# A change to a kernel

A Trainium2 kernel in Tile. Each change is traced through the code before it is run; then its result is given, and at the end why.

## The inputs

From the reference program:

~~~python
kernel_name = 'mk_sandwich_d1_jaxref_r4_da72ca'
_drawn_inputs = setup_inputs
def setup_inputs(seed: int=0):
    np.random.seed(seed)
    _w = jnp.asarray
    def _L0_attn_setup():
        import jax, jax.numpy as jnp
        import numpy as np
        DIM = 256
        DIM_HEAD = 64
        HEADS = DIM // DIM_HEAD
        B, N = (2, 512)
        LN_EPS = 1e-05
        RMS_EPS = 1e-08
        def _rmsnorm(x, gamma):
            d = x.shape[-1]
            norm = jnp.linalg.norm(x, axis=-1, keepdims=True) * d ** (-0.5)
            return x / jnp.maximum(norm, RMS_EPS) * gamma
        def _layernorm(x, gamma, beta):
            mu = jnp.mean(x, axis=-1, keepdims=True)
            var = jnp.var(x, axis=-1, keepdims=True)
            return (x - mu) * jax.lax.rsqrt(var + LN_EPS) * gamma + beta
        key = jax.random.key(seed)
        ks = jax.random.split(key, 8)
        s = DIM ** (-0.5)
        return {'x': jax.random.normal(ks[0], (B, N, DIM), dtype=jnp.float32), 'ln_gamma': jnp.ones((DIM,), jnp.float32), 'ln_beta': jnp.zeros((DIM,), jnp.float32), 'q_gamma': jnp.ones((DIM_HEAD,), jnp.float32), 'k_gamma': jnp.ones((DIM_HEAD,), jnp.float32), 'w_q': jax.random.normal(ks[1], (DIM, DIM), jnp.float32) * s, 'w_k': jax.random.normal(ks[2], (DIM, DIM), jnp.float32) * s, 'w_v': jax.random.normal(ks[3], (DIM, DIM), jnp.float32) * s, 'w_o': jax.random.normal(ks[4], (DIM, DIM), jnp.float32) * s, 'b_o': jnp.zeros((DIM,), jnp.float32)}
    _L0_attn_in = _L0_attn_setup()
    def _L0_ffn_setup():
        import jax, jax.numpy as jnp
        import numpy as np
        B, S, H, E = (2, 2048, 256, 8)
        SCALE = 0.5
        key = jax.random.key(seed)
        k1, k2 = jax.random.split(key)
        x = jax.random.normal(k1, (B, S, H), dtype=jnp.float32)
        gate_w = jax.random.normal(k2, (E, H), dtype=jnp.float32) * 0.02
        coeff = SCALE * (1.0 + 0.05 * jnp.arange(E, dtype=jnp.float32))
        expert_w = coeff[:, None, None] * jnp.eye(H, dtype=jnp.float32)
        return {'x': x, 'gate_w': gate_w, 'expert_w': expert_w}
    _L0_ffn_in = _L0_ffn_setup()
    _d = {'L0_attn_x': _L0_attn_in['x'], 'L0_attn_ln_gamma': _L0_attn_in['ln_gamma'], 'L0_attn_ln_beta': _L0_attn_in['ln_beta'], 'L0_attn_q_gamma': _L0_attn_in['q_gamma'], 'L0_attn_k_gamma': _L0_attn_in['k_gamma'], 'L0_attn_w_q': _L0_attn_in['w_q'], 'L0_attn_w_k': _L0_attn_in['w_k'], 'L0_attn_w_v': _L0_attn_in['w_v'], 'L0_attn_w_o': _L0_attn_in['w_o'], 'L0_attn_b_o': _L0_attn_in['b_o'], 'L0_ffn_gate_w': _L0_ffn_in['gate_w'], 'L0_ffn_expert_w': _L0_ffn_in['expert_w']}
    _x0 = _d['L0_attn_x']
    _d['L0_attn_x'] = jax.random.normal(jax.random.fold_in(jax.random.key(seed), 1), (2, 2048, 256), dtype=_x0.dtype)
    del _x0
    return _d
def setup_inputs(seed=0):
    import zlib
    import numpy as np
    out = dict(_drawn_inputs(seed))
    spreads = {'L0_attn_ln_gamma': (1.0, 0.2),
     'L0_attn_ln_beta': (0.0, 0.1),
     'L0_attn_q_gamma': (1.0, 0.2),
     'L0_attn_k_gamma': (1.0, 0.2),
     'L0_attn_b_o': (0.0, 0.1)}
    factors = {}
    for name, (base, spread) in spreads.items():
        noise = np.random.default_rng([zlib.crc32(name.encode()), seed]).standard_normal(out[name].shape)
        drawn = base * np.exp(spread * noise) if base else spread * noise
        out[name] = jnp.asarray(drawn.astype(out[name].dtype))
    for name, factor in factors.items():
        out[name] = (out[name] * factor).astype(out[name].dtype)
    return out
~~~

## The kernel

This version passes the check below. Parts that the changes do not touch are left out, as marked.

~~~python
from contextlib import ExitStack
from typing import NamedTuple
import concourse.bass as bass
import concourse.tile as tile
from concourse import mybir
from concourse.masks import make_identity, make_upper_triangular
from concourse._compat import with_exitstack
F32 = mybir.dt.float32
I32 = mybir.dt.int32
U32 = mybir.dt.uint32
AF = mybir.ActivationFunctionType
ALU = mybir.AluOpType
AX = mybir.AxisListType
LN_EPS = 1e-5
RMS_EPS = 1e-8
GAMMA_MAX = 5.0
RAISE = 1 / 16
@with_exitstack
def kernel_body(
    ctx: ExitStack,
    tc: tile.TileContext,
    x: bass.AP,
# ... lines 23 to 34 left out
):
    nc = tc.nc
    P = 128
    B, N, D = x.shape
    E = gate_w.shape[0]
    DH = q_gamma.shape[0]
    H = D // DH
    NCH = D // P
    NT = N // P
    NTT = B * NT
    KB = 512
    NKB = N // KB
    QT4 = KB // P
    XG = 4
    HP = P // DH
    const = ctx.enter_context(tc.tile_pool(name="const", bufs=1))
    store = ctx.enter_context(tc.tile_pool(name="store", bufs=1))
# ... lines 52 to 54 left out
    def load_x(g, pool, tag="xg", bufs=2):
        if pool:
            xs[g] = pool.tile([P, XG, D], F32, tag=tag, name=f"x{g}", bufs=bufs)
        elif g not in xs:
            xs[g] = xs[g - 2]
        nc.sync.dma_start(
            out=xs[g],
            in_=x_f[g * XG * P : (g + 1) * XG * P, :].rearrange("(c p) d -> p c d", p=P),
        )
    def x_tile(t):
        return xs[t // XG][:, t % XG, :]
    gq_all = const.tile([P, DH], F32, tag="gq_all", name="gq_all")
    gk_all = const.tile([P, DH], F32, tag="gk_all", name="gk_all")
    early = ctx.enter_context(ExitStack())
    raw = early.enter_context(tc.tile_pool(name="raw_w", bufs=3))
    rows_ln = raw.tile([2 * NCH, P], F32, tag="rows_ln", name="rows_ln", bufs=1)
# ... lines 71 to 75 left out
    def load_raw(raw, src, name, eng=nc.scalar):
        w = raw.tile([P, NCH, D], F32, tag="wraw", name=name)
        eng.dma_start(out=w, in_=src.rearrange("(c p) i -> p c i", p=P))
        return w
    xs[1] = store.tile([P, XG, D], F32, tag="xg1", name="x1")
# ... lines 81 to 83 left out
    ident = const.tile([P, P], F32, tag="ident", name="ident")
    make_identity(nc, ident)
    eps = const.tile([P, 1], F32, tag="eps", name="eps")
    nc.gpsimd.memset(eps, LN_EPS)
    mhalf = const.tile([P, 2 * H], F32, tag="mhalf", name="mhalf")
    nc.gpsimd.memset(mhalf, -0.5)
    half = const.tile([P, 1], F32, tag="half", name="half")
    nc.gpsimd.memset(half, 0.5)
    raised = const.tile([P, 1], F32, tag="raised", name="raised")
    nc.gpsimd.memset(raised, RAISE)
    ones = const.tile([P, DH], F32, tag="ones", name="ones")
    nc.gpsimd.memset(ones, 1.0)
    eidx = const.tile([P, E], F32, tag="eidx", name="eidx")
    for e in range(E):
        nc.gpsimd.memset(eidx[:, e : e + 1], float(e - E))
    g_q = const.tile([P, 1], F32, tag="g_q", name="g_q")
    g_k = const.tile([P, 1], F32, tag="g_k", name="g_k")
# ... lines 101 to 103 left out
    bo = const.tile([P, D], F32, tag="bo", name="bo")
    nc.gpsimd.dma_start(out=bo, in_=b_o.partition_broadcast(P))
    gate_raw = const.tile([E, D], F32, tag="gate_raw", name="gate_raw")
    nc.gpsimd.dma_start(out=gate_raw, in_=gate_w)
    gqk = const.tile([P, DH], F32, tag="gqk", name="gqk")
    nc.vector.tensor_tensor(gqk, gq_all, gk_all, ALU.mult)
    gqk2 = const.tile([P, DH], F32, tag="gqk2", name="gqk2")
    nc.vector.tensor_tensor(gqk2, gqk, gqk, ALU.mult)
    gmx2 = const.tile([P, 1], F32, tag="gmx2", name="gmx2")
    nc.vector.tensor_reduce(gmx2, gqk2, AX.X, ALU.max)
    bounded = const.tile([P, 1], I32, tag="bounded", name="bounded")
    nc.vector.tensor_scalar(bounded, gmx2, GAMMA_MAX**2, None, ALU.is_le)
    bound = const.tile([P, 1], F32, tag="bound", name="bound")
    nc.gpsimd.tensor_tensor(bound, gmx2, half, ALU.pow)
    nbound = const.tile([P, 1], F32, tag="nbound", name="nbound")
    nc.gpsimd.tensor_scalar(nbound, bound, -(DH**0.5), None, ALU.mult)
    psum_w = early.enter_context(
        tc.tile_pool(name="psum_w", bufs=2, space=bass.MemoryType.PSUM)
    )
    def turn_identity(dst, n):
        for _ in range(n):
            nc.tensor.transpose(dst, ident, ident)
    idle = psum_w.tile([P, P], F32, tag="idle", name="idle", bufs=1)
    turn_identity(idle, 12)
    pt = psum_w.tile([P, 2 * NCH], F32, tag="ps_ln", name="pt_ln", bufs=1)
    nc.tensor.transpose(pt, rows_ln, ident[: 2 * NCH, : 2 * NCH])
    cols_ln = const.tile([P, 2 * NCH], F32, tag="cols_ln", name="cols_ln")
    nc.vector.tensor_copy(cols_ln, pt)
    g_ln, b_ln = cols_ln[:, :NCH], cols_ln[:, NCH:]
    dif = const.tile([P, NCH], F32, tag="dif", name="dif")
# ... lines 134 to 136 left out
    share = const.tile([P, NCH, P], F32, tag="share", name="share")
# ... lines 138 to 141 left out
    off = const.tile([E, 1], F32, tag="off", name="off")
    gate_c = const.tile([E, D], F32, tag="gate_c", name="gate_c")
    DG = D + E
    wqkT = const.tile([P, NCH, 2, D], F32, tag="wqkT", name="wqkT")
    wvT = const.tile([P, NCH, DG], F32, tag="wvT", name="wvT")
    woT = const.tile([P, NCH, DG], F32, tag="woT", name="woT")
    gateT = const.tile([P, NCH, E], F32, tag="gateT", name="gateT")
    bias_o = const.tile([P, DG], F32, tag="bias_o", name="bias_o")
    def turn_weight(w, pt, dst, copy=nc.vector.tensor_copy):
        for ic in range(NCH):
            for oc in range(NCH):
                nc.tensor.transpose(
                    pt[:, ic * NCH + oc, :], w[:, oc, ic * P : (ic + 1) * P], ident
                )
        copy(dst, pt.rearrange("p (i o) c -> p i (o c)", i=NCH))
# ... lines 157 to 160 left out
    ):
        pt = psum_w.tile([P, KB // P, P], F32, tag="ps_w", name=name)
# ... lines 163 to 165 left out
    def turn_gate(pt):
        nc.scalar.activation(gate_c, gate_raw, AF.Copy, scale=-1.0 / D, accum_out=off)
        nc.scalar.activation(gate_c, gate_raw, AF.Identity, bias=off)
        for ic in range(NCH):
            nc.tensor.transpose(
                pt[:, ic, :E], gate_c[:, ic * P : (ic + 1) * P], ident[:E, :E]
            )
        nc.scalar.copy(gateT, pt[:, :NCH, :E])
        nc.scalar.copy(wvT[:, :, D:], pt[:, :NCH, :E])
    def add_shares(w, ps):
        n = w.shape[-1]
        for c in range(NCH):
            nc.tensor.matmul(
                ps[:, :n], share[:, c, :], w[:, c, :], start=(c == 0), stop=(c == NCH - 1)
            )
        for c in range(NCH):
            nc.vector.scalar_tensor_tensor(
                w[:, c, :], w[:, c, :], g_ln[:, c : c + 1], ps[:, :n], ALU.mult, ALU.add
            )
    wqk2 = wqkT.rearrange("p c a d -> p c (a d)")
    def turn_outputs(w, ps, turned):
        pt = four(ps("pt_wo"))
        for ic in range(NCH):
# ... lines 189 to 220 left out
        nc.vector.tensor_copy(bias_o[:, D:], pb[:, :E])
    def four(ps):
        return ps.rearrange("p (a c) -> p a c", c=P)
    def choose(small, pg, t, pick=None):
        top = small.tile([P, 1], F32, tag="top", name=f"top{t}")
        nc.vector.tensor_reduce(top, pg, AX.X, ALU.max)
        tied = small.tile([P, E], F32, tag="tied", name=f"tied{t}")
        nc.vector.scalar_tensor_tensor(tied, pg, top, eidx, ALU.is_equal, ALU.mult)
        first = small.tile([P, 1], F32, tag="first", name=f"first{t}")
        nc.vector.tensor_reduce(first, tied, AX.X, ALU.min)
        if pick is None:
            pick = small.tile([P, E], F32, tag="pick", name=f"pick{t}")
        nc.vector.tensor_scalar(pick, eidx, first, None, ALU.is_equal)
        return pick
    def bounded_path():
        psum = path.enter_context(
            tc.tile_pool(name="psum_b", bufs=1, space=bass.MemoryType.PSUM)
        )
        raw = path.enter_context(tc.tile_pool(name="raw_b", bufs=2))
        load_x(1, None)
        wo_raw = load_raw(raw, w_o, "wo_raw", nc.sync)
        small = path.enter_context(tc.tile_pool(name="small_b", bufs=8))
        kv = path.enter_context(tc.tile_pool(name="kv", bufs=2))
# ... lines 244 to 253 left out
        wk = path.enter_context(tc.tile_pool(name="wk", bufs=2))
        route = path.enter_context(tc.tile_pool(name="route", bufs=1))
        dram = path.enter_context(
            tc.tile_pool(name="dram", bufs=1, space=bass.MemoryType.DRAM)
        )
        weTd = dram.tile([E, P, NCH, D], F32, tag="weTd", name="weTd")
        g_q8 = route.tile([P, 1], F32, tag="g_q8", name="g_q8")
        before = route.tile([P, P], F32, tag="before", name="before")
        allones = route.tile([P, P], F32, tag="allones", name="allones")
        col = route.tile([P, P], F32, tag="col", name="col")
        col128 = route.tile([P, NT + E], F32, tag="col128", name="col128")
        token = route.tile([P, NT], F32, tag="token", name="token")
        roots = route.tile([P, NTT], F32, tag="roots", name="roots")
        def weights():
            yield
            add_shares(wqk2, ps_m("shares_qk"))
            yield
            add_shares(wvT[:, :, :D], ps_m("shares_v"))
            turn_gate(four(ps_m("pt_gate")))
            yield
        def scale_g():
            nc.gpsimd.tensor_scalar(g_q8, g_q, DH**-0.5, None, ALU.mult)
            yield
        def turn_rest():
            turned = wk.tile([P, NCH, P], F32, tag="f", name="turned")
            turn_outputs(wo_raw, ps_m, turned)
            yield
        def tables():
            make_upper_triangular(nc, before, 1.0, diag=False)
            nc.gpsimd.memset(allones, 1.0)
            for r, step, per_partition in ((col, 1, 0), (col128, P, 0), (token, P, 1)):
                nc.gpsimd.iota(
                    r,
                    [[step, r.shape[-1]]],
                    base=0,
                    channel_multiplier=per_partition,
                    allow_small_or_imprecise_dtypes=True,
                )
            yield
        def ps_m(name):
            return psum.tile([P, KB], F32, tag="ps_m", name=name, bufs=3)
        def ps_s(name):
            return psum.tile([P, HP, KB], F32, tag="ps_s", name=name, bufs=2)
# ... lines 297 to 305 left out
        def later(*args, **kw):
            return Next(*args, later=True, **kw)
        def rsqrt(dst, src, scale, shift, op):
            n = src.shape[-1]
            t = small.tile([P, 2 * H], F32, tag="rs_t", name="rs_t")
            nc.vector.tensor_scalar(t[:, :n], src, scale, shift, ALU.mult, op)
            nc.gpsimd.tensor_tensor(dst, t[:, :n], mhalf[:, :n], ALU.pow)
        def moments(src, name):
            st = small.tile([P, nc.vector.BN_STATS_DIM], F32, tag="st", name=f"st_{name}")
            nc.vector.bn_stats(st, src)
            mv = small.tile([P, nc.vector.BN_AGGR_DIM], F32, tag="mv", name=f"mv_{name}")
            nc.vector.bn_aggr(mv, st)
            rs = small.tile([P, 1], F32, tag="rs", name=f"rs_{name}")
            return mv, rs
        def norm(src, name, shift=None, give=""):
            mv, rs = moments(src, name)
            if shift is None:
                shift = small.tile([P, 1], F32, tag="shift", name=f"shift_{name}")
# ... lines 324 to 326 left out
            else:
                yield then("ACT", 0.2, give=give)
                sd = small.tile([P, 1], F32, tag="sd", name=f"sd_{name}")
# ... lines 330 to 334 left out
        def norm_on_act(dst, src, name):
            a = small.tile([P, 4], F32, tag="onact", name=f"onact_{name}")
# ... lines 337 to 339 left out
            sq = wk.tile([P, 2 * D], F32, tag="sq", name=f"sq_{name}", bufs=1)
# ... lines 341 to 343 left out
            rs = small.tile([P, 1], F32, tag="rs", name=f"rs_{name}")
            nc.vector.reciprocal(rs, sd)
            yield then("ACT", 0.2)
            shift = small.tile([P, 1], F32, tag="shift", name=f"shift_{name}")
            nc.scalar.activation(shift, less, AF.Copy, scale=rs)
            return rs, shift
        class Batch:
            def __init__(self, b):
                self.b = b
                self.QT = [None] * NKB
                self.done = set()
                self.KT = kv.tile([P, NCH, N], F32, tag="KT", name=f"KT{b}")
                self.V = kv.tile([P, NT, DG], F32, tag="V", name=f"V{b}")
        def project(bt, t):
# ... lines 358 to 363 left out
            xn = wk.tile([P, D], F32, tag="xn", name=f"xn_{n}")
# ... lines 365 to 371 left out
            xnT = wk.tile([P, NCH, P], F32, tag="xnT", name=f"xnT_{n}")
# ... lines 373 to 397 left out
            qk = wk.tile([P, 2 * D], F32, tag="qk", name=f"qk_{n}", bufs=4)
            nc.scalar.copy(qk, pqk)
            nc.scalar.copy(bt.V[:, t, :], pv[:, :DG])
            sq = wk.tile([P, 2 * D], F32, tag="sq", name=f"sq_{n}", bufs=1)
            nc.scalar.activation(sq, qk, AF.Square)
            yield
            ss = small.tile([P, 2 * H], F32, tag="ss", name=f"ss_{n}")
# ... lines 405 to 407 left out
            rn = small.tile([P, 2 * H], F32, tag="rn", name=f"rn_{n}")
# ... lines 409 to 422 left out
            if bt.QT[qb] is None:
                bt.QT[qb] = kv.tile([P, NCH, KB], F32, tag="QT", name=f"QT{n}", bufs=NKB + 1)
# ... lines 425 to 435 left out
        def expert_weights(e):
            w = load_raw(raw, expert_w[e], f"we_raw{e}")
            yield
            yield
            wt = raw.tile([P, NCH, D], F32, tag="wraw", name=f"weT{e}")
            turn_weight(w, four(ps_m(f"pt_we{e}")), wt)
            for c in range(NCH):
                own = wt[:, c, c * P : (c + 1) * P]
                nc.vector.tensor_tensor(own, own, ident, ALU.add)
            nc.sync.dma_start(out=weTd[e], in_=wt)
            yield
# ... lines 447 to 450 left out
        def more_room():
            for i in range(2):
                acc = wk.tile([P, HP, KB], F32, tag="acc", name=f"rows{i}", bufs=2)
                rows.extend(acc[:, r, i : i + D] for r in range(HP) for i in range(0, KB, D))
            p = wk.tile([P, HP, KB], F32, tag="p", name="spare", bufs=5)
            spare.extend(p[:, r, i : i + D] for r in range(HP) for i in range(0, KB, D))
            have["f"] += len(spare)
            KT = batches[-1].KT
# ... lines 459 to 463 left out
        def load_experts():
            nonlocal weD
            v = kv.tile([P, NT, DG], F32, tag="V", name="ring").rearrange("p t d -> p (t d)")
            ring.extend(
                v[:, i * KB : (i + 1) * KB].rearrange("p (c d) -> p c d", d=D)
                for i in range(NT // NCH)
            )
            xg = wk.tile([P, 6, D], F32, tag="rows", name="rows", bufs=1)
            rows.extend(xg[:, i, :] for i in range(6))
            weD = kv.tile([P, NCH, E, D], F32, tag="KT", name="weD")
            for e in range(E):
                nc.sync.dma_start(out=weD[:, :, e, :], in_=weTd[e])
            yield
        class Group:
            def __init__(self, name, n):
                self.name, self.T, self.S, self.met = name, n, n + E - 1, 0
                self.left = self.S
                self.written = 0.0
                self.picks = route.tile([P, n, E], F32, tag=f"picks{name}", name=f"picks{name}")
                self.pos = route.tile([P, n], U32, tag=f"pos{name}", name=f"pos{name}")
                self.src = route.tile([P, self.S], U32, tag=f"src{name}", name=f"src{name}")
                self.exp = route.tile([P, self.S], I32, tag=f"exp{name}", name=f"exp{name}")
                self.away = route.tile([P, n], F32, tag=f"away{name}", name=f"away{name}")
                rows = dict(x2=n * P, x2n=n * P, fn=self.S * P)
                for k, v in rows.items():
                    setattr(self, k, dram.tile([v, D], F32, tag=k + name, name=k + name))
        def order(gr):
            T, S, n = gr.T, gr.S, gr.name
            ps = ps_m(f"rank{n}")
            picks = gr.picks.rearrange("p t e -> p (t e)")
            nc.tensor.matmul(ps[:, : T * E], before, picks, start=True, stop=True)
            nc.tensor.matmul(ps[:, P : P + T * E], allones, picks, start=True, stop=True)
            rank = ps[:, : T * E].rearrange("p (t e) -> p t e", e=E)
            count = ps[:, P : P + T * E].rearrange("p (t e) -> p t e", e=E)
            def te(name):
                return wk.tile([P, NT, E], F32, tag="te", name=f"{name}{n}", bufs=3)[:, :T, :]
            upto = te("count")
            nc.vector.tensor_copy(upto, count)
            k = 1
            while k < T:
                more = te(f"upto{k}_")
                nc.vector.tensor_copy(more[:, :k, :], upto[:, :k, :])
                nc.vector.tensor_tensor(
# ... lines 507 to 510 left out
            over = wk.tile([P, E, NT], F32, tag="over", name=f"over{n}", bufs=1)[:, :, :T]
            nc.vector.tensor_tensor(
                over,
                upto[:, T - 1, :].unsqueeze(2).to_broadcast([P, E, T]),
                col128[:, :T].unsqueeze(1).to_broadcast([P, E, T]),
                ALU.is_gt,
            )
            tiles = small.tile([P, E], F32, tag="tiles", name=f"tiles{n}")
            nc.vector.tensor_reduce(tiles, over, AX.X, ALU.add)
            end = tiles
            k = 1
            while k < E:
                more = small.tile([P, E], F32, tag="tiles", name=f"end{k}_{n}")
# ... lines 524 to 527 left out
            start = small.tile([P, E], F32, tag="start", name=f"start{n}")
            nc.vector.tensor_tensor(start, end, tiles, ALU.subtract)
            w = te("w")
            nc.vector.tensor_tensor(w, upto, count, ALU.subtract)
            nc.vector.tensor_tensor(w, w, rank, ALU.add)
            nc.vector.scalar_tensor_tensor(
                w, start.unsqueeze(1).to_broadcast([P, T, E]), float(P), w, ALU.mult, ALU.add
            )
            nc.vector.tensor_tensor(w, w, gr.picks, ALU.mult)
            pos = small.tile([P, NT], F32, tag="pos", name=f"posf{n}", bufs=1)[:, :T]
            nc.vector.tensor_reduce(pos, w, AX.X, ALU.add)
            nc.vector.tensor_copy(gr.pos, pos)
            yield
            sl = wk.tile([P, NT + E, E - 1], F32, tag="over", name=f"sl{n}", bufs=1)[:, :S, :]
            nc.vector.tensor_tensor(
                sl,
                end[:, : E - 1].unsqueeze(1).to_broadcast([P, S, E - 1]),
                col[:, :S].unsqueeze(2).to_broadcast([P, S, E - 1]),
                ALU.is_le,
            )
            exp = small.tile([P, NT + E], F32, tag="exp", name=f"expf{n}", bufs=1)[:, :S]
            nc.vector.tensor_reduce(exp, sl, AX.X, ALU.add)
            nc.vector.tensor_copy(gr.exp, exp)
            ge = wk.tile([P, NT, NT + E], F32, tag="ge", name=f"ge{n}", bufs=1)[:, :T, : S + 1]
            nc.vector.tensor_tensor(
                ge,
                pos.unsqueeze(2).to_broadcast([P, T, S + 1]),
                col128[:, : S + 1].unsqueeze(1).to_broadcast([P, T, S + 1]),
                ALU.is_ge,
            )
            tile_1 = small.tile([P, NT], F32, tag="t1", name=f"t1{n}", bufs=1)[:, :T]
            nc.vector.tensor_reduce(tile_1, ge, AX.X, ALU.add)
            row = small.tile([P, NT], F32, tag="row", name=f"row{n}", bufs=1)[:, :T]
            nc.vector.tensor_scalar(row, tile_1, -float(P), float(P), ALU.mult, ALU.add)
            nc.vector.tensor_tensor(row, row, pos, ALU.add)
            ids = wk.tile([P, NT, NT + E], F32, tag="ids", name=f"ids{n}", bufs=1)[:, :T, :S]
            nc.vector.tensor_tensor(ids, ge[:, :, :S], ge[:, :, 1:], ALU.subtract)
            nc.vector.tensor_tensor(
                ids, ids, token[:, :T].unsqueeze(2).to_broadcast([P, T, S]), ALU.mult
            )
            inrow = []
            for t in range(0, T, QT4):
                eq = wk.tile([P, 2 * D], F32, tag="qk", name=f"inrow{n}_{t}", bufs=4)
                inrow.append(eq.rearrange("p (t d) -> p t d", d=P))
                nc.vector.tensor_tensor(
                    inrow[-1],
                    row[:, t : t + QT4].unsqueeze(2).to_broadcast([P, QT4, P]),
                    col.unsqueeze(1).to_broadcast([P, QT4, P]),
                    ALU.is_equal,
                )
            yield
            ps = ps_m(f"src{n}")
            for t in range(T):
                nc.tensor.matmul(
                    ps[:, :S],
                    inrow[t // QT4][:, t % QT4, :],
                    ids[:, t, :],
                    start=(t == 0),
                    stop=(t == T - 1),
                )
            nc.vector.tensor_copy(gr.src, ps[:, :S])
            at = now + 1 - gr.pace
            for j in range(S):
                at += 0.34 if at >= len(steps) // PAIR + lead else gr.pace
                g = opens(early(places(gr, j)), Next("POOL", 1.3), 0, lambda: 0.0 if ring and rows else None)
                queue.append((at, g))
            for t in range(T):
                at += 0.5 if at >= len(steps) // PAIR + lead else 1
                g = opens(early(collect(gr, t)), Next("POOL", 1.3), 3, lambda: None if gr.left else gr.written)
                queue.append((at + 4, g))
            queue.sort(key=lambda q: q[0])
            yield
        def places(gr, j):
            n = f"{gr.name}{j}"
            assert ring and rows, "a tile of places with no room"
            w, xg = ring.pop(0), rows.pop(0)
            nc.gpsimd.indirect_dma_start(
                out=xg,
                out_offset=None,
                in_=gr.x2n[:, :],
                in_offset=bass.IndirectOffsetOnAxis(ap=gr.src[:, j : j + 1], axis=0),
                bounds_check=gr.T * P - 1,
                oob_is_err=False,
            )
            e = nc.values_load(
                gr.exp[0:1, j : j + 1],
                engines=[mybir.EngineType.SP],
                min_val=0,
                max_val=E - 1,
            )
            nc.sync.dma_start(
                out=w, in_=weTd[bass.ds(e, 1)].rearrange("e p c d -> p (e c) d")
            )
            yield later("PE", 0.3, 3.0, take="mx")
            if attending and gr.pace == 1:
                yield later("PE", 0.3, take="mx", give="mx")
            pt = ps_m(f"pt_g{n}")
            for c in range(NCH):
                nc.tensor.transpose(
                    pt[:, c * P : (c + 1) * P], xg[:, c * P : (c + 1) * P], ident
                )
            yield then("ACT", 0.4)
            xT = wk.tile([P, NCH, P], F32, tag="xT", name=f"xT{n}", bufs=4)
            nc.scalar.copy(xT, pt[:, :D].rearrange("p (c n) -> p c n", n=P))
            rows.append(xg)
            yield later("PE", 0.9, take="mf", give="m")
            pe = ps_m(f"pe{n}")[:, :D]
            for c in range(NCH):
                nc.tensor.matmul(
                    pe, xT[:, c, :], w[:, c, :], start=(c == 0), stop=(c == NCH - 1)
                )
            ring.append(w)
            f = spare.pop() if spare else None
            own = f is None
            if own:
                f = wk.tile([P, D], F32, tag="fl", name=f"f{n}", bufs=5)
            yield then("ACT", 1.5 if j % 3 == 0 else 0.4, give="x")
            if attending or j % 3:
                nc.scalar.copy(f, pe)
                yield then("DVE", 0.7, give="m")
                scale, shift = yield from norm(f, f"f{n}")
            else:
                scale, shift = yield from norm_on_act(f, pe, f"f{n}")
            yield later("ACT", 0.6)
            nc.scalar.activation(f, f, AF.Identity, bias=shift, scale=scale)
            nc.sync.dma_start(out=gr.fn[j * P : (j + 1) * P, :], in_=f)
            gr.left -= 1
            gr.written = max(gr.written, clock + 2.5)
            yield later("", 0.0, 2.5)
            if not own:
                spare.append(f)
            yield later("", 0.0, give="f")
        free = []
        def collect(gr, t):
            n = f"{gr.name}{t}"
            if attending:
                z = wk.tile([P, 2 * D], F32, tag="fg", name=f"fg{n}")
            else:
                if not free:
                    qt = kv.tile([P, NCH, KB], F32, tag="QT", name=f"fg{n}", bufs=NKB + 1)
                    free.extend(qt[:, c, :] for c in range(NCH))
                z = free.pop(0)
            o, x2 = z[:, :D], z[:, D:]
            nc.gpsimd.indirect_dma_start(
                out=o,
                out_offset=None,
                in_=gr.fn[:, :],
                in_offset=bass.IndirectOffsetOnAxis(ap=gr.pos[:, t : t + 1], axis=0),
                bounds_check=gr.S * P - 1,
                oob_is_err=False,
            )
            nc.sync.dma_start(out=x2, in_=gr.x2[t * P : (t + 1) * P, :])
            yield later("DVE", 0.5, 3.0)
            if attending:
                yield later("DVE", 0.5)
            nc.vector.scalar_tensor_tensor(
                o, x2, gr.away[:, t : t + 1], o, ALU.add, ALU.add
            )
            tt = gr.first + t
            nc.sync.dma_start(out=out_f[tt * P : (tt + 1) * P, :], in_=o)
            yield later("", 0.0)
        def tokens(bt, qb, j, oTs, gr):
# ... lines 690 to 700 left out
            if gr:
                y = wk.tile([P, DG], F32, tag="y", name=f"y{tt}", bufs=3)
                xr = wk.tile([P, D], F32, tag="xr", name=f"xr{tt}")
            else:
                kept = wk.tile([P, HP, KB], F32, tag="p", name=f"kept{tt}", bufs=5)
# ... lines 706 to 711 left out
            else:
                away = small.tile([P, 1], F32, tag="away", name=f"away{tt}")
# ... lines 714 to 716 left out
            x2 = wk.tile([P, D], F32, tag="x2", name=f"x2_{tt}", bufs=4)
            nc.vector.scalar_tensor_tensor(x2, y[:, :D], scale, xr, ALU.mult, ALU.add)
            weight = small.tile([P, 1], F32, tag="weight", name=f"weight{tt}")
            nc.vector.tensor_tensor(weight, scale, roots[:, tt : tt + 1], ALU.mult)
            score = small.tile([P, E], F32, tag="score", name=f"score{tt}")
# ... lines 722 to 732 left out
            if gr:
                x2n = wk.tile([P, D], F32, tag="x2n", name=f"x2n{tt}")
# ... lines 735 to 751 left out
            EB = KB // D
            for e in range(E):
# ... lines 754 to 770 left out
                if (e + 1) % (HP * EB):
                    z = wk.tile([P, D], F32, tag="f", name=f"f{tt}_{e}")
# ... lines 773 to 788 left out
        def early(g):
            firsts.add(g)
            return g
        firsts, begun = set(), {}
        have = dict(m=3, s=2, x=4, f=4)
        def settle(g, step):
            if step is None or step is running:
                nexts.pop(g, None)
                return
            nexts[g] = step
            for k in step.give:
                have[k] += 1
        nexts = {}
        def advance(g):
            while True:
                step = nexts.get(g) or opening.pop(g, None)
                for k in step.take if step else ():
                    have[k] -= 1
                step = next(g, running)
                settle(g, step)
                if step is None or step is running or step.later:
                    return step is not running
# ... lines 811 to 825 left out
        def finish():
            nonlocal clock
            ready, clear = {}, {}
            while queue or running:
# ... lines 830 to 856 left out
                else:
                    ready[g] = end + (step.wait if step else 0.0)
        opening, gates, order_of = {}, {}, {}
        clock = 0.0
        def opens(g, step, order, gate=None):
            opening[g], order_of[g] = step, order
            if gate:
                gates[g] = gate
            return g
        batches = [Batch(b) for b in range(B)]
        for t in range(NT):
            queue.append((t, project(batches[0], t)))
        steps = [
            (b, qb, c, kc)
            for b in range(B)
# ... lines 872 to 876 left out
        for name, first, n, pace in (("A", 0, NT, 1), ("B", NT, NT - QT4, 0.6)):
            groups.append(Group(name, n))
            groups[-1].first, groups[-1].pace = first, pace
        queue.append((NT + NT * NKB + 4, load_experts()))
        queue.append((0, weights()))
# ... lines 882 to 884 left out
        PAIR = 2
        def fetch(g):
            load_x(g, None)
            yield
        def projected(t):
            return NT + 4 + 3 * t
        for t in range(NT):
            queue.append((projected(t), project(batches[1], t)))
# ... lines 893 to 898 left out
        def ready(i):
            b, qb, c, kc = steps[i]
            return batches[b].done.issuperset({kc, *range(qb * QT4, (qb + 1) * QT4)})
        def scores(i):
# ... lines 903 to 914 left out
            p = wk.tile([P, HP, KB], F32, tag="p", name=f"p{i}", bufs=5)
            nc.scalar.activation(p, s, AF.Exp, bias=nbound)
            return p
        def block_sums(i, acc, oT):
            sm = ps_m(f"sm{i}")
            for r in range(HP):
                nc.tensor.matmul(
                    sm[r * DH : (r + 1) * DH, :], ones, acc[:, r, :], start=True, stop=True
                )
            yield then("DVE", 1.1)
            share, slot = sm, attending
            for j in range(QT4):
                cols = bass.ts(j, P)
                nc.vector.reciprocal(acc[:, 0, cols], share[:, cols])
                nc.vector.tensor_tensor(oT[:, cols], oT[:, cols], acc[:, 0, cols], ALU.mult)
                normed[i, j] = clock + 0.2
                if slot and j == 0:
                    nc.scalar.copy(acc[:, 0, P:], sm[:, P:])
                    share = acc[:, 0]
                if j + 1 < QT4:
                    step = Next("DVE", 1.1, later=slot, give="m" if slot and j == 0 else "")
                    yield step
            yield later("", 0.0, give="" if slot else "m")
        def add(i, p):
            nonlocal acc, first
            kc = steps[i][3]
            if kc == 0:
                first = p
            elif kc == 1:
                acc = wk.tile([P, HP, KB], F32, tag="acc", name=f"acc{i}", bufs=2)
                nc.vector.tensor_tensor(acc, first, p, ALU.add)
            else:
                nc.vector.tensor_tensor(acc, acc, p, ALU.add)
        def weigh(i, p):
            nonlocal po
            b, qb, c, kc = steps[i]
            if kc == 0:
                po = psum.tile([P, KB], F32, tag="ps_o", name=f"po{i}", bufs=1)
# ... lines 953 to 966 left out
        while not all(ready(i) for i in range(PAIR)):
            between(now)
            now += 1
        held = [scores(i) for i in range(PAIR)]
        for g in range(len(steps) // PAIR):
            mine = range(g * PAIR, (g + 1) * PAIR)
            following = [i + PAIR for i in mine if i + PAIR < len(steps)]
            while not all(ready(i) for i in following):
                between(now)
                now += 1
            lead = now - g
            ahead = [scores(i) for i in following]
            for i, p in zip(mine, held):
# ... lines 980 to 984 left out
            held = ahead
            b, qb, c, kc = steps[mine[-1]]
            if kc == NT - 1:
                oT = wk.tile([P, KB], F32, tag="oT", name=f"oT{g}", bufs=4)
                nc.scalar.copy(oT, po)
                w = opens(block_sums(g, acc, oT), Next("PE", 1.0, take="m"), 0)
                queue.append((now, w))
                oTs.append(oT)
                if c == NCH - 1:
                    tt = b * NT + qb * QT4
                    gr = next((g for g in groups if g.first <= tt < g.first + g.T), None)
                    last = gr and tt + QT4 == gr.first + gr.T
                    gap = 1 if last else 4 if following else 1
                    for j in range(QT4):
                        w = tokens(batches[b], qb, j, oTs, gr)
                        end = (len(steps) // PAIR - 1, j)
                        opens(w, Next("PE", 0.5, take="m"), 0, lambda end=end: normed.get(end))
                        queue.append((now + 1 + gap * j, w))
# ... lines 1003 to 1007 left out
    def general_path():
        psum = path.enter_context(
            tc.tile_pool(name="psum_g", bufs=1, space=bass.MemoryType.PSUM)
        )
        raw = path.enter_context(tc.tile_pool(name="raw_g", bufs=2))
        small = path.enter_context(tc.tile_pool(name="small_g", bufs=4))
        gst = path.enter_context(tc.tile_pool(name="gst", bufs=1))
        weT = gst.tile([P, NCH, E, D], F32, tag="weT", name="weT")
# ... lines 1016 to 1018 left out
        def ps_s(name):
            return psum.tile([P, KB], F32, tag="ps_s", name=name, bufs=5)
        def ps_t(name):
            return psum.tile([P, KB // P, P], F32, tag="ps_t", name=name, bufs=2)
        def ps_o(name):
            return psum.tile([P, DH], F32, tag="ps_o", name=name, bufs=1)
# ... lines 1025 to 1027 left out
        turned = gst.tile([P, NCH, P], F32, tag="turned", name="turned")
        turn_outputs(load_raw(raw, w_o, "wo_raw"), ps_s, turned)
        def norm_scalars(src, name):
            st = small.tile([P, nc.vector.BN_STATS_DIM], F32, tag="st", name=f"st_{name}")
            nc.vector.bn_stats(st, src)
            mv = small.tile([P, nc.vector.BN_AGGR_DIM], F32, tag="mv", name=f"mv_{name}")
            nc.vector.bn_aggr(mv, st)
            sd = small.tile([P, 1], F32, tag="sd", name=f"sd_{name}")
            nc.scalar.activation(sd, mv[:, 1:2], AF.Sqrt, bias=eps)
            rs = small.tile([P, 1], F32, tag="rsd", name=f"rsd_{name}")
            nc.vector.reciprocal(rs, sd)
            return mv[:, 0:1], rs
        def layernorm(dst, src, name):
            mean, rs = norm_scalars(src, name)
            nc.vector.tensor_scalar(dst, src, mean, rs, ALU.subtract, ALU.mult)
        ys = [gst.tile([P, D], F32, tag=f"y{t}", name=f"y{t}") for t in range(NTT)]
        with ExitStack() as attn_ctx:
            kv = attn_ctx.enter_context(tc.tile_pool(name="kv", bufs=1))
            wk = attn_ctx.enter_context(tc.tile_pool(name="wk", bufs=2))
            def project(b):
                QT = kv.tile([P, NCH, N], F32, tag="QT", name=f"QT{b}")
                KT = kv.tile([P, NCH, N], F32, tag="KT", name=f"KT{b}")
                V = kv.tile([P, NT, D], F32, tag="V", name=f"V{b}")
                xns, qkns = {}, {}
                def norms(t):
                    n = f"{b}_{t}"
                    x1 = wk.tile([P, D], F32, tag="x1", name=f"x1_{n}")
                    layernorm(x1, x_tile(b * NT + t), f"a{n}")
                    xn = wk.tile([P, D], F32, tag="xn", name=f"xn_{n}")
                    layernorm(xn, x1, f"b{n}")
                    xns[t] = xn
                def products(t):
# ... lines 1060 to 1064 left out
                    xnT = wk.tile([P, NCH, P], F32, tag="xnT", name=f"xnT_{n}")
# ... lines 1066 to 1091 left out
                    sq = wk.tile([P, 2 * D], F32, tag="sq", name=f"sq_{n}", bufs=1)
                    nc.scalar.activation(sq, pqk, AF.Square)
                    ss = small.tile([P, 2 * H], F32, tag="ss", name=f"ss_{n}")
# ... lines 1095 to 1097 left out
                    sc = small.tile([P, 2 * H], F32, tag="sc", name=f"sc_{n}")
# ... lines 1099 to 1101 left out
                    nr = small.tile([P, 2 * H], F32, tag="nr", name=f"nr_{n}")
                    nc.scalar.activation(nr, sc, AF.Sqrt)
                    rn = small.tile([P, 2 * H], F32, tag="rn", name=f"rn_{n}")
                    nc.vector.reciprocal(rn, nr)
                    qkn = wk.tile([P, 2 * D], F32, tag="qkn", name=f"qkn_{n}")
# ... lines 1107 to 1141 left out
            def attend(b, QT, KT, V):
                osbs = {}
                def scores(qt, h):
# ... lines 1145 to 1148 left out
                    mx4 = small.tile([P, NKB], F32, tag="mx4", name=f"mx4_{n}")
# ... lines 1150 to 1160 left out
                    nmx = small.tile([P, 1], F32, tag="nmx", name=f"nmx_{n}")
                    nc.vector.tensor_reduce(nmx, mx4, AX.X, ALU.max, negate=True)
                    p = wk.tile([P, N], F32, tag="p", name=f"p_{n}")
                    sum4 = small.tile([P, NKB], F32, tag="sum4", name=f"sum4_{n}")
# ... lines 1165 to 1173 left out
                def values(qt, h, p, sum4):
                    n = f"{b}_{qt}_{h}"
                    G = KB // P
                    pT = wk.tile([P, NT, P], F32, tag="pT", name=f"pT_{n}", bufs=1)
                    po = ps_o(f"po{n}")
                    def weigh(g):
                        for j in range(G):
                            kc = g * G + j
                            nc.tensor.matmul(
                                po,
                                pT[:, kc, :],
                                V[:, kc, h * DH : (h + 1) * DH],
                                start=(kc == 0),
                                stop=(kc == NT - 1),
                            )
# ... lines 1189 to 1199 left out
                    tot = small.tile([P, 1], F32, tag="tot", name=f"tot_{n}")
                    nc.vector.tensor_reduce(tot, sum4, AX.X, ALU.add)
                    rt = small.tile([P, 1], F32, tag="rt", name=f"rt_{n}")
                    nc.vector.reciprocal(rt, tot)
                    if h == 0:
                        osbs[qt] = wk.tile([P, D], F32, tag="osb", name=f"osb_{b}_{qt}")
# ... lines 1206 to 1208 left out
                def project_out(qt):
# ... lines 1210 to 1214 left out
                    oT = wk.tile([P, NCH, P], F32, tag="oT", name=f"oT_{n}")
# ... lines 1216 to 1237 left out
        ffn = path.enter_context(tc.tile_pool(name="ffn", bufs=3))
        x2s, x2ns, banks, picks, fs = {}, {}, {}, {}, {}
        def residual(t):
            zn = ffn.tile([P, D], F32, tag="zn", name=f"zn{t}")
            layernorm(zn, ys[t], f"z{t}")
            x2 = ffn.tile([P, D], F32, tag="x2", name=f"x2_{t}", bufs=5)
            nc.gpsimd.tensor_tensor(x2, x_tile(t), zn, ALU.add)
            x2n = ffn.tile([P, D], F32, tag="x2n", name=f"x2n{t}")
            layernorm(x2n, x2, f"y{t}")
            x2s[t], x2ns[t] = x2, x2n
        def experts(t):
# ... lines 1249 to 1251 left out
            xT = ffn.tile([P, NCH, P], F32, tag="xT", name=f"xT{t}")
# ... lines 1253 to 1259 left out
            EB = KB // D
# ... lines 1261 to 1272 left out
        def combine(t):
            f = x2ns.pop(t)
            pick = picks.pop(t)
            EB = KB // D
            for e in range(E):
                g = ffn.tile([P, D], F32, tag="f", name=f"f{t}_{e}", bufs=4)
# ... lines 1279 to 1289 left out
        def finish(t):
            fn = ffn.tile([P, D], F32, tag="fn", name=f"fn{t}")
            layernorm(fn, fs.pop(t), f"f{t}")
            o = ffn.tile([P, D], F32, tag="o", name=f"o{t}")
            nc.gpsimd.tensor_tensor(o, x2s.pop(t), fn, ALU.add)
            nc.sync.dma_start(out=out_f[t * P : (t + 1) * P, :], in_=o)
# ... lines 1296 to 1309 left out
_INS = [
# ... lines 1311 to 1323 left out
_OUTS = [((2, 2048, 256), "float32")]
def kernel(**inputs):
# ... lines 1326 to 1332 left out
    for name in _INS:
        a = _np.ascontiguousarray(inputs[name])
        arrays[f"in_{name}_dram"] = a
        args.append(nc.dram_tensor(f"in_{name}_dram", a.shape, _mybir.dt.from_np(a.dtype), kind="ExternalInput").ap())
    for i, (shape, dtype) in enumerate(_OUTS):
        dt = _mybir.dt.from_np(_np.dtype(dtype))
        args.append(nc.dram_tensor(f"out_{i}_dram", shape, dt, kind="ExternalOutput").ap())
# ... lines 1340 to 1345 left out
~~~

## The check

Each version is built for the chip and then run in the instruction-level simulator with its race detector on. The run must end, and the outputs must be finite and agree with the reference within bounds. A version can fail by a data race, a semaphore race, a deadlock, NaN or inf, wrong values, a read of memory that it has not written, or a refusal by the build. The simulator fills memory that was never written with NaN and refuses most reads of bytes that still belong to an earlier tile. Tile gives a tile its slot at its first write; tiles of one tag take their slots in the order in which the code first writes them, while other ready work may be reordered; a deadlock over slots is found when the kernel is built.

## Change 1, to the kernel above

~~~diff
--- before.py
+++ after.py
@@ -257,12 +257,13 @@
             tc.tile_pool(name="dram", bufs=1, space=bass.MemoryType.DRAM)
         )
         weTd = dram.tile([E, P, NCH, D], F32, tag="weTd", name="weTd")
+        GT = NT + QT4
         g_q8 = route.tile([P, 1], F32, tag="g_q8", name="g_q8")
         before = route.tile([P, P], F32, tag="before", name="before")
         allones = route.tile([P, P], F32, tag="allones", name="allones")
         col = route.tile([P, P], F32, tag="col", name="col")
-        col128 = route.tile([P, NT + E], F32, tag="col128", name="col128")
-        token = route.tile([P, NT], F32, tag="token", name="token")
+        col128 = route.tile([P, GT + E], F32, tag="col128", name="col128")
+        token = route.tile([P, GT], F32, tag="token", name="token")
         roots = route.tile([P, NTT], F32, tag="roots", name="roots")
         def weights():
             yield
@@ -492,11 +493,11 @@
             ps = ps_m(f"rank{n}")
             picks = gr.picks.rearrange("p t e -> p (t e)")
             nc.tensor.matmul(ps[:, : T * E], before, picks, start=True, stop=True)
-            nc.tensor.matmul(ps[:, P : P + T * E], allones, picks, start=True, stop=True)
+            nc.tensor.matmul(ps[:, KB // 2 : KB // 2 + T * E], allones, picks, start=True, stop=True)
             rank = ps[:, : T * E].rearrange("p (t e) -> p t e", e=E)
-            count = ps[:, P : P + T * E].rearrange("p (t e) -> p t e", e=E)
+            count = ps[:, KB // 2 : KB // 2 + T * E].rearrange("p (t e) -> p t e", e=E)
             def te(name):
-                return wk.tile([P, NT, E], F32, tag="te", name=f"{name}{n}", bufs=3)[:, :T, :]
+                return wk.tile([P, GT, E], F32, tag="te", name=f"{name}{n}", bufs=3)[:, :T, :]
             upto = te("count")
             nc.vector.tensor_copy(upto, count)
             k = 1
@@ -508,7 +509,7 @@
                 )
                 upto = more
                 k *= 2
-            over = wk.tile([P, E, NT], F32, tag="over", name=f"over{n}", bufs=1)[:, :, :T]
+            over = wk.tile([P, E, GT], F32, tag="over", name=f"over{n}", bufs=1)[:, :, :T]
             nc.vector.tensor_tensor(
                 over,
                 upto[:, T - 1, :].unsqueeze(2).to_broadcast([P, E, T]),
@@ -534,40 +535,41 @@
                 w, start.unsqueeze(1).to_broadcast([P, T, E]), float(P), w, ALU.mult, ALU.add
             )
             nc.vector.tensor_tensor(w, w, gr.picks, ALU.mult)
-            pos = small.tile([P, NT], F32, tag="pos", name=f"posf{n}", bufs=1)[:, :T]
+            pos = small.tile([P, GT], F32, tag="pos", name=f"posf{n}", bufs=1)[:, :T]
             nc.vector.tensor_reduce(pos, w, AX.X, ALU.add)
             nc.vector.tensor_copy(gr.pos, pos)
             yield
-            sl = wk.tile([P, NT + E, E - 1], F32, tag="over", name=f"sl{n}", bufs=1)[:, :S, :]
+            sl = wk.tile([P, GT + E, E - 1], F32, tag="over", name=f"sl{n}", bufs=1)[:, :S, :]
             nc.vector.tensor_tensor(
                 sl,
                 end[:, : E - 1].unsqueeze(1).to_broadcast([P, S, E - 1]),
                 col[:, :S].unsqueeze(2).to_broadcast([P, S, E - 1]),
                 ALU.is_le,
             )
-            exp = small.tile([P, NT + E], F32, tag="exp", name=f"expf{n}", bufs=1)[:, :S]
+            exp = small.tile([P, GT + E], F32, tag="exp", name=f"expf{n}", bufs=1)[:, :S]
             nc.vector.tensor_reduce(exp, sl, AX.X, ALU.add)
             nc.vector.tensor_copy(gr.exp, exp)
-            ge = wk.tile([P, NT, NT + E], F32, tag="ge", name=f"ge{n}", bufs=1)[:, :T, : S + 1]
+            ge = wk.tile([P, GT, GT + E], F32, tag="ge", name=f"ge{n}", bufs=1)[:, :T, : S + 1]
             nc.vector.tensor_tensor(
                 ge,
                 pos.unsqueeze(2).to_broadcast([P, T, S + 1]),
                 col128[:, : S + 1].unsqueeze(1).to_broadcast([P, T, S + 1]),
                 ALU.is_ge,
             )
-            tile_1 = small.tile([P, NT], F32, tag="t1", name=f"t1{n}", bufs=1)[:, :T]
+            tile_1 = small.tile([P, GT], F32, tag="t1", name=f"t1{n}", bufs=1)[:, :T]
             nc.vector.tensor_reduce(tile_1, ge, AX.X, ALU.add)
-            row = small.tile([P, NT], F32, tag="row", name=f"row{n}", bufs=1)[:, :T]
+            row = small.tile([P, GT], F32, tag="row", name=f"row{n}", bufs=1)[:, :T]
             nc.vector.tensor_scalar(row, tile_1, -float(P), float(P), ALU.mult, ALU.add)
             nc.vector.tensor_tensor(row, row, pos, ALU.add)
-            ids = wk.tile([P, NT, NT + E], F32, tag="ids", name=f"ids{n}", bufs=1)[:, :T, :S]
+            ids = wk.tile([P, GT, GT + E], F32, tag="ids", name=f"ids{n}", bufs=1)[:, :T, :S]
             nc.vector.tensor_tensor(ids, ge[:, :, :S], ge[:, :, 1:], ALU.subtract)
             nc.vector.tensor_tensor(
                 ids, ids, token[:, :T].unsqueeze(2).to_broadcast([P, T, S]), ALU.mult
             )
             inrow = []
             for t in range(0, T, QT4):
-                eq = wk.tile([P, 2 * D], F32, tag="qk", name=f"inrow{n}_{t}", bufs=4)
+                tag, bufs = ("qk", 4) if t < 4 * QT4 else ("sq", 1)
+                eq = wk.tile([P, 2 * D], F32, tag=tag, name=f"inrow{n}_{t}", bufs=bufs)
                 inrow.append(eq.rearrange("p (t d) -> p t d", d=P))
                 nc.vector.tensor_tensor(
                     inrow[-1],
@@ -592,7 +594,7 @@
                 g = opens(early(places(gr, j)), Next("POOL", 1.3), 0, lambda: 0.0 if ring and rows else None)
                 queue.append((at, g))
             for t in range(T):
-                at += 0.5 if at >= len(steps) // PAIR + lead else 1
+                at += 0.5 if at >= len(steps) // PAIR + lead else gr.pace
                 g = opens(early(collect(gr, t)), Next("POOL", 1.3), 3, lambda: None if gr.left else gr.written)
                 queue.append((at + 4, g))
             queue.sort(key=lambda q: q[0])
@@ -874,7 +876,7 @@
             for kc in range(NT)
         ]
         groups = []
-        for name, first, n, pace in (("A", 0, NT, 1), ("B", NT, NT - QT4, 0.6)):
+        for name, first, n, pace in (("A", 0, GT, 0.8), ("B", GT, NT - 2 * QT4, 0.6)):
             groups.append(Group(name, n))
             groups[-1].first, groups[-1].pace = first, pace
         queue.append((NT + NT * NKB + 4, load_experts()))
@@ -985,7 +987,7 @@
             held = ahead
             b, qb, c, kc = steps[mine[-1]]
             if kc == NT - 1:
-                oT = wk.tile([P, KB], F32, tag="oT", name=f"oT{g}", bufs=4)
+                oT = wk.tile([P, KB], F32, tag="oT", name=f"oT{g}", bufs=3)
                 nc.scalar.copy(oT, po)
                 w = opens(block_sums(g, acc, oT), Next("PE", 1.0, take="m"), 0)
                 queue.append((now, w))
~~~

### Trace

1. The diff, hunk by hunk.
 - `GT = NT + QT4` is new; `col128` becomes `[P, GT + E]`, `token` becomes `[P, GT]` (pool `route`).
 - `order`: the count matmul moves from column `P` to `KB // 2` of the `ps_m` bank, and `te` tiles grow to `[P, GT, E]`.
 - `over`, `sl`, `pos`, `exp`, `ge`, `t1`, `row`, `ids` grow from NT to GT.
 - `inrow`: the tile with `t >= 4 * QT4` takes tag `sq`, bufs 1, in place of `qk`, bufs 4.
 - `collect` queueing steps by `gr.pace` in place of 1.
 - Groups: A is `(0, GT, 0.8)`, B is `(GT, NT - 2 * QT4, 0.6)`.
 - `oT` goes from bufs 4 to bufs 3.

2. Numbers. The inputs give B=2, N=2048, D=256, E=8, DH=64, so H=4, NCH=2, NT=16, NTT=32, KB=512, NKB=4, QT4=4, HP=2. GT=20. Group A: T=20, S=27, tiles 0..19. Group B: first 20, T=8, S=15, tiles 20..27. Tiles 28..31 have no group, as before, when A held 0..15 and B held 16..27. The boundary 20 is a multiple of QT4, so `gr.first <= tt < gr.first + gr.T` places each block of four wholly. `last` is true for A at tt=16 and for B at tt=24.

3. PSUM columns in `order`. For A, T*E=160, so rank fills 0..159 and count fills 256..415. The old offset 128 would have overlapped at 160 columns; 256 does not. Both lie within 512 fp32, one bank. Each matmul is `start=True, stop=True`, on disjoint columns; the second clears bits, not data, by the Trainium skill's page on PSUM, and nothing accumulates onto the first. `rank` and `count` use the same offsets. Closed by `count = ps[:, KB // 2 : KB // 2 + T * E]`.

4. The scan: `k` = 1, 2, 4, 8, 16 while k < 20, five rounds. Each takes a new `te` with bufs 3 and reads `upto`. Lines 507 to 510 are partly shown by the hunk: `upto = more`, `k *= 2`. `count` is PSUM and is read again at `w = upto - count`; only one PSUM input there. `upto` is live into `w`; three slots hold the last `more`, its predecessor and `w`. Fine.

5. Shape fits. `col128[:, : S + 1]` needs 28 columns; the tile has GT+E=28. `ge` is `[20, 28]` sliced `:S+1`=28: exact. `ids` `[20, 28]` sliced to 27. `sl` `[28, 7]` sliced to 27. `exp` 28 to 27. `token` 20. `col[:, :S]` has 128. The `src` matmul writes 27 columns. Does any shared tag now mismatch? `over` carries 8*20=160 and 28*7=196 floats under one tag, sized to the maximum. `small` tag `pos` is `[P, GT]`. All uses are sliced by T.

6. `token` and `col128` iota: `[[step, r.shape[-1]]]` follows the shape, so the new columns are written before use. Largest token id is 19*128+127=2559, under `gr.T * P - 1` = 2559. DRAM `x2n` has 20*128 rows, `fn` 27*128, both derived from n. `src` rows with no token become 0, which is a written row.

7. `inrow`: A has t = 0, 4, 8, 12, 16. Would five `qk` tiles with bufs 4 deadlock? All five live until the matmuls, so the fifth needs another tag; `t < 4 * QT4` sends t=16 to `sq`. `sq` is `[P, 2 * D]`, same shape, bufs 1, matching `project` and `norm_on_act`. Who holds `sq`? In `project`, `sq` is written then read by the unprinted sum after a `yield`. A `project` that is still open needs its own reader of `sq`, which reads no `inrow`. Conversely `inrow`[4] is read by the matmuls after the next `yield` of `order`. Between, `norm_on_act` or `project` may write a new `sq`, code-ordered after; it waits for the release of `inrow`[4], whose reader is emitted later in code.

8. Is that a cycle? The later `sq` writer sits on ACT, in order. The matmuls for `src` need `ids` and `inrow` (DVE) and a `ps_m` slot. If the ACT writer is emitted between the two halves of `order`, ACT stalls until PE runs the src matmuls. PE items emitted between might wait on ACT (an exp result or a copy emitted after the stalled `sq` write), while the src matmuls follow them on PE. That would be a cycle if instructions kept emission order. `ps_m` tiles are first written in code order, three slots, and an earlier `ps_m` could be waiting on ACT. For ACT to be blocked, a `project` or `norm_on_act` must emit `sq` in that window.

9. When does `order` of A run? It needs picks of tiles 0..19, so it follows the block b=1, qb=0, both c. By then `scores` of batch 1 has required `batches[1].done` to hold every kc in 0..15, since steps (b=1, qb=0) run kc 0..15. So every `kc` of batch 1 is projected through `done`; all 16 projects have written and read `sq`. That closes the `project` side. Previously A followed batch 0 (`projected(t)` reaches 20+45=65). `norm_on_act` is used in `places` only when not `attending` and j % 3 == 0, after `order` queued A's places; B's T=8 uses only `qk`. A's places come after its matmuls. So no `sq` writer falls in the window.

10. `oT` bufs 3. Each (b, qb) makes two oT, c=0 and c=1, read by `tokens` of that block. A third is made at the next qb's c=0, 16 steps of pairs... steps per (qb, c) are 16, so 8 pair iterations apart. The tokens are queued at now+1+4j, j=0..3, so j=3 enters at now+13, after the next oT (now+8) and before the one after (now+16). At now+8 live: two old plus one new = 3. At now+16 the fourth write needs the first pair's c=0 slot, whose readers in tokens j=3 began at now+13.

11. Does tokens j=3 emit its oT reads before the write at now+16? `tokens` body lines 690 to 700 are left out and `between` too. If it were late, the slot release merely needs a later-emitted PE read, while the ACT copy waits; PE writes the po slot, `ps_o` bufs 1: the next `weigh` waits on the `oT` copy freeing `po`, and then PE order could block. Tiles of one tag go in order, and the tokens matmul needs `ps_m` and oT. With gap 4, three iterations of slack remain; the printed lines show no cycle. The final block uses gap 1 and has no successor.

12. Pacing. `gr.pace == 1` in `places` is now never true for A at 0.8: the `later("PE", 0.3, take="mx", give="mx")` yield is skipped, which takes and gives the same counts, so balance holds. `at = now + 1 - gr.pace` is a float in the queue, as 0.6 was for B. `collect`'s gate stays `None if gr.left else gr.written`.

13. Space. `ge` and `ids` grow from 16*24*4=1536 to 20*28*4=2240 bytes; wk has bufs overridden to 1, so +1408. `te` +384, `over` +112, group A +~300 and B less, small tags about +80. `oT` loses 2048 bytes. Net near +100 bytes or so, and `col128`/`token` +32. Group B's routes shrink by 4*(8+1+1+1+1)*4, A's grow by the same, so zero net. The total cannot be formed from the printed lines.

14. `ring` and `QT` use: `collect` while attending takes `fg`; otherwise `QT` slots, four per two tiles, as before. Group A's later start moves its places nearer the end, with `load_experts` queued at NT+NT*NKB+4=84; ring gates on `ring and rows`.

15. Weighing. Shapes, offsets, bounds and tags all follow GT consistently, and the exact fits (28 of 28) hold. The riskiest access is the fifth `inrow` in the one `sq` slot, closed by `ready`, which requires all batch 1 projects done; next is `oT` with three slots, where lines left out leave some chance of a slot deadlock. The forecast is a pass.

Verdict before the run: it passes the check (chance of passing: 73 in 100).

### Result

The version deadlocked.

~~~text
DeadlockException: Deadlock detected!
Tile fgA15_6679 (needed by I-6683, InstDMACopy from kernel.py::681) is waiting for a slot of tag 'fg' of pool 'wk' (bufs=2); all of that tag's slots are held by fgA13_6580, fgA14_6613.
If the tiles on a line above must be live at the same time, raise bufs= for their tag or give some of them another tag.
  line 1342, in kernel: with _tile.TileContext(nc) as tc:
~~~

## Trying a fix

The message says that `fgA15`, needed by a DMA copy in `collect`, waits for one of the two `fg` slots, held by `fgA13` and `fgA14`. While `attending`, `collect` holds its tile over two `later` yields until the `out_f` DMA; only two may overlap. The change queues A's collects by `gr.pace`, 0.8 instead of 1, so five open in four steps and three can be live: two likely start in one step and the third in the next. The third tile's write then precedes `fgA13`'s release in the code. A third slot is needed at the new pace. More `fg` buffers cost 2 KiB per partition; the four same-sized `qk` slots have finished batch 1's projections, so every third collect can borrow one.

~~~diff
--- before.py
+++ after.py
@@ -664,5 +664,6 @@
             n = f"{gr.name}{t}"
             if attending:
-                z = wk.tile([P, 2 * D], F32, tag="fg", name=f"fg{n}")
+                tag, bufs = ("qk", 4) if t % 3 == 2 else ("fg", 2)
+                z = wk.tile([P, 2 * D], F32, tag=tag, name=f"fg{n}", bufs=bufs)
             else:
                 if not free:
~~~

Any three consecutive collects now hold at most two `fg` tiles and one `qk` tile, and an `fg` slot returns after three collects, 2.4 steps at pace 0.8. B's `order` writes two `inrow` tiles, so `qk` needs about three of its four slots. No space is added. The risk is a second slot wait hidden by this one, in `oT`, `fl` or the `QT` tiles after attention, whose schedule is left out; a pass is more likely than not. Chance of passing: 70 in 100.

The patched version passed the check.

The run confirms that giving every third attending collect a `qk` slot ends the slot deadlock for the check; the patched version was not run on a chip. It cures the fault and keeps the 0.8 spacing; the price is that collects share `qk` with `inrow`. The step positions are guesses at left-out lines. Counted from the patch's hunk at 664, line 681 of the message is the `x2` load on `nc.sync`, which also issues the `out_f` store; the run does not show that this queue alone closes the cycle. More `bufs` for `fg` would be another place, if SBUF has room.

## Why change 1 failed

The check states the rule behind the slot wait: a tile gets its slot at its first write, and tiles of one tag are first written in code order. A collect opened while earlier ones hold every slot of its tag therefore depends on releases that stand later in the code. Before the change, collects stepped `at` by 1 below the threshold, and two slots were enough; neither `collect` nor its gate tests for a free slot, so that spacing is what the printed lines offer as the protection. Lines that schedule the collects are left out.

On a chip. The build stops while the instructions are being ordered, so no program exists and nothing reaches a chip.

The trace in hindsight. Step 12 went wrong. It never takes up the new `collect` spacing that step 1 lists: it tests `gr.pace == 1` in `places` for the counts of `take` and `give`, and closes on the gate `None if gr.left else gr.written`. It never asks how many tiles `collect` holds while attending. Step 14 names `fg` but adds only "as before", though its rate had changed. Its "four per two tiles" is unclear: one `QT` tile of `[P, NCH, KB]` is split into NCH = 2 pieces of 2 * D columns, so one slot serves two collects.

Step 12 also says the skipped yield "takes and gives the same counts, so balance holds"; the counts do balance, but the change also drops a delay there, which the step leaves unexamined. Steps 10 and 11 spent their care on `oT`, which the patched version keeps at bufs=3. Step 13's +112 for the shared `over` tag is right: `sl` sets it, and it goes from 168 to 196 floats. Other sums of that step are wrong: group A's tiles grow by 192 bytes, not about 300, as the step's own last product shows, and the four `small` tags grow by 64. With `oT` losing 2048 and `col128` and `token` adding 32, the printed tags shrink by 48 bytes per partition before any padding, where the step has a growth near 100. Step 6 calls the largest token id "under" a bound that it equals, which is harmless. Step 15 ranks the fifth `inrow` and then `oT` as the riskiest; that ranking is false, since `fg` is the tag that fails.

To carry over. When a change alters how often a generator that holds a pool tile across yields is started, or how long it stays open, count how many can be open at once against the `bufs` of that tile's tag.
